# A change to a kernel

A Trainium2 kernel in raw Bass. Each change is traced through the code before it is run; then its result is given, and at the end why.

## The kernel

This version passes the check below. Parts that the changes do not touch are left out, as marked.

~~~python
from contextlib import ExitStack
import concourse.bass as bass
from concourse import mybir
ALU = mybir.AluOpType
ACT = mybir.ActivationFunctionType
AX_X = mybir.AxisListType.X
F32 = mybir.dt.float32
I32 = mybir.dt.int32
P = 128
LN_EPS = 1e-5
FP4_BLOCK = 16
FP4_MAGIC = 0.75 * 2.0**23
# ... lines 13 to 32 left out
):
    BATCH, SEQ, DM = x.shape
    DI = conv_w.shape[0]
    TAPS = conv_w.shape[2]
    N = A_log.shape[1]
    FF = w_gate.shape[0]
    HALF = SEQ // 2
    CH = HALF // P
    BLKS = DI // P
    DD = P // N
    QG = 4
    NT = P // DD
    IG = NT // QG
    FC = (FF + P - 1) // P
    FPAD = FC * P
    FREM = FF - (FC - 1) * P
# ... lines 49 to 52 left out
    FRONT, SCAN, GATE, EPI1, EPI2 = range(5)
# ... lines 54 to 65 left out
    with ExitStack() as ctx:
        def sb(name, shape, dt=F32):
            return ctx.enter_context(nc.sbuf_tensor(name, shape, dt))
        def sem(name):
            return ctx.enter_context(nc.semaphore(name))
# ... lines 71 to 74 left out
        minus_half = sb("minus_half", [P, CH])
# ... lines 76 to 82 left out
        columns = sb("columns", [P, 41])
# ... lines 84 to 90 left out
        x_main = sb("x_main", [P, BLKS, TAPS - 1 + SEQ])
        xc = sb("xc", [P, BLKS, HALF])
        Dx = sb("Dx", [P, BLKS, 2 * SEQ])
        x_tok = sb("x_tok", [P, 4 * CH, DI])
        gate_z = sb("gate_z", [P, BLKS, 2 * SEQ])
# ... lines 96 to 108 left out
        y_gated = sb("y_gated", [P, BLKS, SEQ])
        x_epi = sb("x_epi", [P, HALF])
        proj = sb("proj", [P, HALF])
        res = sb("res", [P, HALF])
        x1_ring = sb("x1_ring", [P, 2, HALF])
        x1qT = sb("x1qT", [P, HALF])
        out_sb = sb("out_sb", [P, CH, P])
        ff_ab = sb("ff_ab", [P, 2, CH, FPAD])
        ff_a = ff_ab[:, 0, :, :]
        ff_b = ff_ab[:, 1, :, :]
        ff_c = sb("ff_c", [P, CH, FF])
        hqT = sb("hqT", [P, CH, FPAD])
        ff_c_flat = ff_c[:, :, :].rearrange("p c m -> p (c m)")
        x1b = ff_c_flat[:, 0:HALF]
        res3 = ff_c_flat[:, HALF:2 * HALF]
        stats = sb("stats", [P, 3, CH, 6])
# ... lines 125 to 130 stand in the diff
        dbx_ps = ctx.enter_context(nc.psum_tensor("dbx_ps", [P, 2, 512], F32))
        y_ps = ctx.enter_context(nc.psum_tensor("y_ps", [P, 2, 512], F32))
        front_ps = ctx.enter_context(nc.psum_tensor("front_ps", [P, 2, 512], F32))
        epi_ps = ctx.enter_context(nc.psum_tensor("epi_ps", [P, 2, 512], F32))
# ... lines 135 to 140 left out
        FW = 2 * FC * P
        ffw_raw = dA[:, 0:2, :].rearrange("p a t -> p (a t)")[:, 0:FW + FF]
        ffw_t = dA[:, 2:4, :].rearrange("p a t -> p (a t)")[:, 0:FW + FF]
        ffw_m = hs[:, 0:2, :].rearrange("p a t -> p (a t)")[:, 0:FW + FF]
# ... lines 145 to 152 left out
        set_act = sem("set_act")
        ffw_pad = sem("ffw_pad")
        ffw_ready = sem("ffw_ready")
        ffw_pe = sem("ffw_pe")
# ... lines 157 to 162 stand in the diff
        dt_chain = sem("dt_chain")
        dt_ready = sem("dt_ready")
        Bdt_ready = sem("Bdt_ready")
        diag_ready = sem("diag_ready")
# ... lines 167 to 171 left out
        hc_ready = sem("hc_ready")
        summed = sem("summed")
        gated = sem("gated")
        epi1_filled = sem("epi1_filled")
# ... lines 176 to 181 stand in the diff
        s_ready = sem("s_ready")
        normed = [sem(f"normed{n}") for n in range(2)]
        x1q_ready = sem("x1q_ready")
        silu_ready = sem("silu_ready")
# ... lines 186 to 196 stand in the diff
                engine.wait_ge(signal, value)
                return
# ... lines 199 to 206 stand in the diff
                    with engine.Fori(s0, s1) as s:
                        body(s, parts)
        def half_at(f):
# ... lines 210 to 215 stand in the diff
            return b.unsqueeze(len(b.shape)).broadcast_to(list(like.shape))
        block = ctx.enter_context(nc.Block())
        @block.sync
        def _(sp):
            def load_x_front(f):
                sp.dma_start(x_front[:, :, :],
                             x_halves[:, bass.ds(f, 1), :, :].rearrange("p a c m -> p (a c) m")).then_inc(x_loaded, 16)
# ... lines 223 to 237 left out
            for n, w in enumerate((w_gate, w_up)):
# ... lines 239 to 241 left out
                sp.dma_start(ffw_raw[0:FREM, at + full:at + FC * P], w[full:FF, :]).then_inc(ffw_loaded, 16)
            sp.dma_start(ffw_raw[:, FW:FW + FF], w_down).then_inc(ffw_loaded, 16)
# ... lines 244 to 269 left out
        def _(pool):
            G = nc.gpsimd
            held = pool.alloc_register("held_pool")
            pool.reg_mov(held, 0)
            G.memset(ffw_raw[:, :], 0.0).then_inc(ffw_pad, 1)
            G.memset(ident[:, :], 0.0).then_inc(consts, 1)
            G.memset(ones[:, :], 1.0).then_inc(consts, 1)
            G.memset(sel_sum[:, :, :], 1.0).then_inc(consts, 1)
            G.memset(ones_row[:, :], 1.0).then_inc(consts, 1)
            G.memset(minus_half[:, :], -0.5).then_inc(consts, 1)
            G.memset(x_main[:, :, 0:TAPS - 1], 0.0).then_inc(consts, 1)
# ... lines 281 to 286 left out
            G.affine_select(out=sel_sum[:, :, :], in_=sel_sum[:, :, :], compare_op=ALU.is_ge, fill=0.0, base=N - 1,
                            pattern=[[-N * DD, IG], [N, 32]], channel_multiplier=-1).then_inc(consts, 1)
            pool.wait_ge(set_dve, SET_DVE)
            def softplus(f, stage):
                if stage == 0:
                    wait_apart(pool, sp_ready, f + 1, held)
                    G.tensor_scalar(sp_low[:, :], sp_exp[:, :], 1.0, -1.0, ALU.add, ALU.add).then_inc(dt_chain, 1)
                    pool.wait_ge(dt_chain, 3 * f + 1)
                    G.tensor_tensor(sp_low[:, :], sp_exp[:, :], sp_low[:, :], ALU.subtract).then_inc(dt_chain, 1)
                    pool.wait_ge(dt_chain, 3 * f + 2)
                    G.tensor_tensor(sp_low[:, :], sp_log[:, :], sp_low[:, :], ALU.add).then_inc(dt_chain, 1)
                    pool.wait_ge(dt_chain, 3 * f + 3)
                    G.tensor_tensor(dt_tok[:, :], sp_max[:, :], sp_low[:, :], ALU.add).then_inc(dt_ready, 1)
                if stage == 1:
                    pool.wait_ge(dt_ready, f + 1)
                    G.tensor_tensor(dt_diag[:, :, :], ident[:, :].unsqueeze(1).broadcast_to([P, CH, P]),
                                    dt_tok[:, :].unsqueeze(2).broadcast_to([P, CH, P]), ALU.mult)\
                        .then_inc(diag_ready, 1)
                    wait_apart(pool, dt_ready, f + 1, held)
                    G.tensor_tensor(Bdt_tok[:, bass.ds((f & 3) * CH, CH), :], ssm_tok[:, :, 0:N],
                                    dt_tok[:, :].unsqueeze(2).broadcast_to([P, CH, N]), ALU.mult)\
                        .then_inc(Bdt_ready, 1)
            def times_C(t, k):
                wait_apart(pool, scanned, DA_RING - 1 + 16 * t + k + 1, held)
                h = hs[:, k % H_RING, :]
                G.tensor_tensor(h, h, C_rep[:, bass.ds(batch_at(t), SEQ)], ALU.mult).then_inc(hc_ready, 1)
            def rsqrt(e, n):
# ... lines 314 to 319 stand in the diff
                    if stage == 0:
                        pool.wait_ge(normed[0], e + 1)
                    else:
                        pool.wait_ge(aff_chain, 2 * e + 1)
                    g = gamma_beta[:, stage:stage + 1, :].broadcast_to([P, CH, P])
                    G.tensor_tensor(r, r, g, [ALU.mult, ALU.add][stage]).then_inc(aff_chain, 1)
                else:
                    pool.wait_ge(aff_chain, 2 * e + 2)
                    G.tensor_tensor(res[:, :], res[:, :], x_epi[:, :], ALU.add).then_inc(s_ready, 1)
            def hidden_times_scale(e2):
                wait_apart(pool, epi2_chain, EPI2_ROUNDED * (e2 + 1) + (EPI2_LINKS - EPI2_ROUNDED) * e2, held)
                q = ff_a[:, :, 0:FF].rearrange("p c (g w) -> p c g w", w=FP4_BLOCK)
                G.tensor_tensor(ff_b[:, :, 0:FF].rearrange("p c (g w) -> p c g w", w=FP4_BLOCK), q,
                                to_blocks(scale[:, :], q), ALU.mult).then_inc(hq_ready, 1)
# ... lines 334 to 363 stand in the diff
            A.activation(A_neg[:, :], A_neg[:, :], ACT.Copy, scale=-1.0).then_inc(set_act, 1)
            act.wait_ge(set_act, 2)
            act.wait_ge(set_dve, SET_DVE)
            act.wait_ge(consts, 6)
            def in_b(n):
                return columns[:, 32 + n:33 + n]
            def filled(f, n):
                act.wait_ge(front_filled, 12 * f + n + 1)
                return front_ps[:, n % 2, :]
# ... lines 373 to 389 stand in the diff
                act.wait_ge(Bdt_ready, f)
                A.activation(ssm_tok[:, :, :],
                             filled(f, 7).rearrange("p (c w) -> p c w", c=CH)[:, :, 0:2 * N + 1], ACT.Copy)\
                    .then_inc(front_drained, 1)
                act.wait_ge(front_drained, 12 * f + 8)
                z = ssm_tok[:, :, 2 * N]
                A.activation(sp_max[:, :], z, ACT.Relu).then_inc(sp_chain, 1)
                A.activation(sp_exp[:, :], z, ACT.Abs).then_inc(sp_chain, 1)
            def drain_C(f):
                A.activation(C_rep[:, bass.ds(half_at(f), HALF)], filled(f, 8), ACT.Identity,
                             bias=C_b[:, 0:1]).then_inc(front_drained, 1)
            def exp_dt(f):
                act.wait_ge(sp_chain, 3 * f + 2)
                A.activation(sp_exp[:, :], sp_exp[:, :], ACT.Exp, scale=-1.0).then_inc(sp_chain, 1)
            def log_dt(f):
                act.wait_ge(sp_chain, 3 * f + 3)
                A.activation(sp_log[:, :], sp_exp[:, :], ACT.Ln, bias=1.0).then_inc(sp_ready, 1)
            def drain_x_tok(f, j):
                A.activation(x_tok[:, bass.ds((f & 3) * CH + 2 * j, 2), :],
                             filled(f, 9 + j).rearrange("p (c m) -> p c m", c=2), ACT.Copy).then_inc(front_drained, 1)
            def drain_dt(f):
                A.activation(dt_rep[:, bass.ds(half_at(f), HALF)], filled(f, 11), ACT.Copy)\
                    .then_inc(front_drained, 1)
            def exp_dA(t, k):
                if k == 0:
                    act.wait_ge(front_drained, 12 * (t & 14) + 24)
                act.wait_ge(scanned, 16 * t + k)
                i, q = k // QG, k % QG
                A.activation(dA[:, k % DA_RING, :], dt_rep[:, bass.ds(batch_at(t), SEQ)], ACT.Exp,
                             scale=A_neg[:, bass.ds((t & 1) * NT + q * IG + i, 1)]).then_inc(dA_ready, 1)
# ... lines 420 to 422 left out
            def drain_proj(e):
                A.activation(proj[:, :], epi1_bank(e, 0), ACT.Identity, bias=columns[:, 40:41])\
                    .then_inc(epi1_drained, 1)
            def drain_x1qT(e):
                A.activation(x1qT[:, :], epi1_bank(e, 2), ACT.Copy).then_inc(epi1_drained, 1)
            def drain_gate_up(e, c):
                act.wait_ge(epi1_filled, 7 * e + c + 4)
                A.activation(ff_ab[:, :, c, 0:FF], epi_ps[:, :, 0:FF], ACT.Copy).then_inc(epi1_drained, 1)
# ... lines 431 to 436 stand in the diff
            def body(s, parts):
                f, t, e, e2 = s, s - 2, s - 4, s - 5
# ... lines 439 to 486 stand in the diff
            held = dve.alloc_register("held_dve")
            dve.reg_mov(held, 0)
            done = [0]
# ... lines 490 to 496 left out
            put(V.tensor_copy(columns[:, :], dbx_ps[:, 1, 0:41]))
# ... lines 498 to 507 left out
            for n in range(BLKS):
# ... lines 509 to 511 left out
            for n in range(BLKS):
# ... lines 513 to 533 left out
            def quantise_ffn_weights():
# ... lines 535 to 554 left out
                V.memset(ff_ab[:, :, :, FF:FPAD], 0.0).then_inc(ffw_ready, 1)
            def place_ffn_weights():
                dve.wait_ge(ffw_pe, 1)
                V.tensor_copy(ffn_wT[:, 0:FF], epi_ps[:, 0, 0:FF]).then_inc(ffw_ready, 1)
                V.tensor_copy(ffn_wT[:, FF:2 * FF], epi_ps[:, 1, 0:FF]).then_inc(ffw_ready, 1)
                V.tensor_copy(down_wT[:, 0:FC - 1, :],
                              y_ps[:, 0, 0:(FC - 1) * P].rearrange("p (c m) -> p c m", m=P)).then_inc(ffw_ready, 1)
                V.tensor_copy(down_wT[0:FREM, FC - 1, :], y_ps[0:FREM, 1, 0:P]).then_inc(ffw_ready, 1)
            def times_x(t, k):
                if k == 0:
                    dve.wait_ge(Bdt_ready, (t & 14) + 2)
                    dve.wait_ge(front_drained, 12 * (t & 14) + 23)
# ... lines 567 to 569 left out
                v = x_tok[:, bass.ds((t & 2) * CH, 2 * CH), bass.ds((t & 1) * P + channel, DD)]
                b = Bdt_tok[:, bass.ds((t & 2) * CH, 2 * CH), :]
                V.tensor_tensor(dbx[:, k % 2, :, :].rearrange("p c (d n) -> p c d n", n=N),
                                v.unsqueeze(3).broadcast_to([P, 2 * CH, DD, N]),
                                b.unsqueeze(2).broadcast_to([P, 2 * CH, DD, N]), ALU.mult).then_inc(dbx_ready, 1)
            def scan(t, k, n):
                h, at = hs[:, k % H_RING, :], slice(n * 512, (n + 1) * 512)
                dve.wait_ge(dbx_placed, 32 * t + 2 * k + n + 1)
                if n == 0:
# ... lines 579 to 581 left out
                    V.tensor_tensor_scan(h[:, at], dA[:, k % DA_RING, at], dbx_ps[:, n, :], 0.0, ALU.mult, ALU.add)\
                        .then_inc(half_scanned, 1)
                else:
                    dve.wait_ge(half_scanned, 16 * t + k + 1)
                    V.tensor_tensor_scan(h[:, at], dA[:, k % DA_RING, at], dbx_ps[:, n, :], h[:, 511:512],
# ... lines 587 to 592 stand in the diff
                                y_ps[:, :, :].rearrange("p a t -> p (a t)"),
                                gate_z[:, bass.ds(t & 1, 1), bass.ds(batch_at(t), SEQ)].rearrange("p a t -> p (a t)"),
                                ALU.mult).then_inc(gated, 1)
            epi1_done, epi2_done = [0], [0]
            def after_epi1(e):
                dve.wait_ge(epi1_chain, EPI1_LINKS * e + epi1_done[0])
            def after_epi2(e2):
                dve.wait_ge(epi2_chain, EPI2_LINKS * e2 + epi2_done[0])
# ... lines 601 to 603 left out
            def done_epi2(ins):
                epi2_done[0] += 1
                ins.then_inc(epi2_chain, 1)
            def token_stats(n, r):
                for c in range(CH):
                    last = V.bn_stats(stats[:, n, c, :], r[:, c * P:(c + 1) * P])
                return last
            def token_moments(n):
                for c in range(CH):
# ... lines 613 to 618 stand in the diff
                for c in range(CH):
                    last = V.tensor_scalar(to[:, c * P:(c + 1) * P], r[:, c * P:(c + 1) * P], mv[:, n, c, 0:1],
                                           rstd[:, n, c:c + 1], ALU.subtract, ALU.mult)
                return last
            out_flat = out_sb[:, :, :].rearrange("p c m -> p (c m)")
            res_blocks = res[:, :].rearrange("p (g w) -> p g w", w=FP4_BLOCK)
            proj_blocks = proj[:, :].rearrange("p (g w) -> p g w", w=FP4_BLOCK)
            X1_BLOCKS = CH * DM // FP4_BLOCK
# ... lines 627 to 735 stand in the diff
                    dve.wait_ge(stored, 16 * e2)
                    normalise(e2, 2, res3, out_flat).then_inc(out_ready, 1)
            def epilogue(e, e2, parts, at):
                if parts[EPI2]:
                    epi2_stage(e2, at)
                if parts[EPI1]:
                    epi1_stage(e, at)
            def body(s, parts):
                t, e, e2 = s - 2, s - 4, s - 5
                epi1_done[0] = epi2_done[0] = 0
                if parts[SCAN]:
                    times_x(t, 0)
                for k in range(NT):
                    if parts[SCAN]:
                        if k + 1 < NT:
                            times_x(t, k + 1)
                    epilogue(e, e2, parts, k)
                    if parts[SCAN]:
                        scan(t, k, 0)
                    epilogue(e, e2, parts, k + 0.1)
                    if parts[SCAN]:
                        scan(t, k, 1)
                    if parts[GATE] and k == 1:
                        gate(t - 1, e, parts[EPI1])
# ... lines 760 to 767 stand in the diff
            pe.sem_inc(summed)
            pe.wait_ge(consts, 7)
            pe.wait_ge(w_loaded, 16 * 12)
            for n in range(4):
                last = T.transpose(dbx_ps[:, 0, n * P:(n + 1) * P], in_w_raw[:, n, :], ident[:, :])
            last.then_inc(set_pe, 1)
            T.transpose(dbx_ps[:, 1, 0:41], rows_raw[0:41, :], ident[0:41, 0:41])
            for n in range(BLKS):
                T.transpose(dbx_ps[:, 1, 64 + n * (2 * N + 1):64 + (n + 1) * (2 * N + 1)],
                            xproj_raw[:, n * P:(n + 1) * P], ident[0:2 * N + 1, 0:2 * N + 1])
                last = T.transpose(dbx_ps[:, 1, 256 + n * P:256 + (n + 1) * P], out_w_raw[:, n * P:(n + 1) * P],
                                   ident[:, :])
            last.then_inc(set_pe, 1)
# ... lines 781 to 785 left out
            def place_ffn_weights():
                pe.wait_ge(ffw_dve, FFW_LINKS)
                for n in range(2):
                    for c in range(FC):
                        w = P if c < FC - 1 else FREM
                        T.transpose(epi_ps[:, n, c * P:c * P + w], ffw_raw[0:w, (n * FC + c) * P:(n * FC + c + 1) * P],
                                    ident[0:w, 0:w])
                for c in range(FC):
                    w = P if c < FC - 1 else FREM
                    to = y_ps[:, 0, c * P:(c + 1) * P] if c < FC - 1 else y_ps[0:FREM, 1, 0:P]
                    last = T.transpose(to, ffw_raw[:, FW + c * P:FW + c * P + w], ident[:, :])
                last.then_inc(ffw_pe, 1)
                pe.wait_ge(ffw_ready, 6)
            def front_bank(f, n):
                pe.wait_ge(front_drained, 12 * f + max(n - 1, 0))
                return front_ps[:, n % 2, :]
            def x_transposed(f):
                pe.wait_ge(x_loaded, 16 * f + 16)
                to = front_bank(f, 0)
                for c in range(CH):
                    last = T.transpose(to[:, c * P:(c + 1) * P], x_front[:, c, :], ident[:, :])
                last.then_inc(front_filled, 1)
            def in_proj(f, n, m):
                to = front_bank(f, n)
                if n == 1:
                    pe.wait_ge(front_drained, 12 * f + 1)
                T.matmul(to, in_wT[:, m * P:(m + 1) * P], xT[:, :], start=True, stop=True).then_inc(front_filled, 1)
            def conv(f, n, m, part):
                if part == 0:
                    to = front_bank(f, n)
                else:
                    to = front_ps[:, n % 2, :]
                for tap in (2 * part, 2 * part + 1):
                    last = T.matmul(to, conv_diag[:, m, tap, :],
                                    x_main[:, m, bass.ds((f & 1) * HALF + tap, HALF)],
                                    start=(tap == 0), stop=(tap == TAPS - 1))
                if part == 1:
                    last.then_inc(front_filled, 1)
            def x_proj_C(f):
                to = front_bank(f, 8)
                for m in range(BLKS):
                    last = T.matmul(to, C_w[:, m, :], xc[:, m, :], start=(m == 0), stop=(m == BLKS - 1))
# ... lines 828 to 834 stand in the diff
                        T.matmul(o, xc[:, m, c * P:(c + 1) * P], xproj_T[:, m, :], start=(m == 0), stop=False)
                    last = T.matmul(o, ones_row[:, :], xproj_b[:, :], start=False, stop=True)
                last.then_inc(front_filled, 1)
            def xc_transposed(f, j):
                to = front_bank(f, 9 + j)
                for c in range(2):
                    for m in range(BLKS):
                        last = T.transpose(to[:, (c * BLKS + m) * P:(c * BLKS + m + 1) * P],
                                           xc[:, m, (2 * j + c) * P:(2 * j + c + 1) * P], ident[:, :])
                last.then_inc(front_filled, 1)
            def spread_dt(f):
                to = front_bank(f, 11)
                pe.wait_ge(diag_ready, f + 1)
                T.matmul(to, ones[:, :], dt_diag[:, :, :].rearrange("p c m -> p (c m)"), start=True, stop=True)\
                    .then_inc(front_filled, 1)
            def place_dbx(t, k):
                pe.wait_ge(dbx_ready, 16 * t + k + 1)
                for n in range(2):
# ... lines 853 to 856 left out
                    for c in range(CH):
                        last = T.transpose(dbx_ps[:, n, c * P:(c + 1) * P], dbx[:, k % 2, n * CH + c, :], ident[:, :])
                    last.then_inc(dbx_placed, 1)
# ... lines 860 to 866 left out
            def sum_states(t, i):
                pe.wait_ge(hc_ready, 16 * t + QG * (i + 1))
                for n in range(2):
                    for q in range(QG):
                        last = T.matmul(y_ps[32 * q:32 * q + 32, n, :], sel_sum[:, i, :],
# ... lines 872 to 874 left out
                last.then_inc(summed, 1)
            def out_proj(e):
                pe.wait_ge(epi1_drained, 6 * e)
                pe.wait_ge(gated, (e & 14) + 2)
                for m in range(BLKS):
                    last = T.matmul(epi_ps[:, 0, :], out_wT[:, m, :], y_gated[:, m, bass.ds((e & 1) * HALF, HALF)],
                                    start=(m == 0), stop=(m == BLKS - 1))
                last.then_inc(epi1_filled, 1)
            def to_tokens(e):
                pe.wait_ge(epi1_drained, 6 * e + 1)
                for c in range(CH):
                    last = T.transpose(epi_ps[:, 0, c * P:(c + 1) * P], proj[:, c * P:(c + 1) * P], ident[:, :])
                last.then_inc(epi1_filled, 1)
            def x1q_transposed(e):
                pe.wait_ge(x1q_ready, e + 1)
                for c in range(CH):
                    last = T.transpose(epi_ps[:, 0, c * P:(c + 1) * P], proj[:, c * P:(c + 1) * P], ident[:, :])
                last.then_inc(epi1_filled, 1)
            def gate_up(e, c):
                if c == 0:
                    pe.wait_ge(last_res_ready, e)
                pe.wait_ge(epi1_drained, 6 * e + 2 + c)
                for n in range(2):
                    last = T.matmul(epi_ps[:, n, 0:FF], x1qT[:, c * P:(c + 1) * P], ffn_wT[:, n * FF:(n + 1) * FF],
                                    start=True, stop=True)
                last.then_inc(epi1_filled, 1)
            def hq_transposed(e2, c):
                if c == 0:
                    pe.wait_ge(hq_ready, e2 + 1)
                    pe.wait_ge(last_res_ready, e2)
                pe.wait_ge(epi2_drained, 4 * e2 + c)
# ... lines 906 to 969 stand in the diff
        'L0_ffn_w_down']
def kernel(**inputs):
    import numpy as _np
# ... lines 973 to 986 left out
~~~

## The check

Each version is built for the chip and then run in the instruction-level simulator with its race detector on. The run must end, and the outputs must be finite and agree with the reference within bounds. A version can fail by a data race, a semaphore race, a deadlock, NaN or inf, wrong values, a read of memory that it has not written, or a refusal by the build. The simulator fills memory that was never written with NaN and refuses most reads of bytes that still belong to an earlier tile.

## Change 1, to the kernel above

~~~diff
--- before.py
+++ after.py
@@ -125,6 +125,7 @@
         mv = sb("mv", [P, 3, CH, 2])
         var_eps = sb("var_eps", [P, 3, CH])
         rstd = sb("rstd", [P, 3, CH])
+        minus_mean = sb("minus_mean", [P, 2, CH])
         amax = sb("amax", [P, CH * QF])
         scale = sb("scale", [P, CH * QF])
         inv = sb("inv", [P, CH * QF])
@@ -157,6 +158,7 @@
         ffw_dve = sem("ffw_dve")
         front_filled = sem("front_filled")
         front_drained = sem("front_drained")
+        z_ready = sem("z_ready")
         dx_ready = sem("dx_ready")
         sp_chain = sem("sp_chain")
         sp_ready = sem("sp_ready")
@@ -176,6 +178,7 @@
         epi1_drained = sem("epi1_drained")
         res_ready = sem("res_ready")
         var_ready = [sem(f"var_ready{n}") for n in range(3)]
+        rstd_chain = [sem(f"rstd_chain{n}") for n in range(2)]
         rstd_ready = [sem(f"rstd_ready{n}") for n in range(3)]
         epi1_chain = sem("epi1_chain")
         aff_chain = sem("aff_chain")
@@ -186,11 +189,12 @@
         epi2_filled = sem("epi2_filled")
         epi2_drained = sem("epi2_drained")
         epi2_chain = sem("epi2_chain")
+        hidden_ready = sem("hidden_ready")
         hq_ready = sem("hq_ready")
         last_res_ready = sem("last_res_ready")
         out_ready = sem("out_ready")
         SET_COLUMNS, SET_BIAS, SET_DVE = 1, 5, 17
-        EPI1_LINKS, EPI2_LINKS, EPI2_ROUNDED = 13, 12, 10
+        EPI1_LINKS, EPI2_LINKS, EPI2_ROUNDED = 13, 11, 9
         FFW_LINKS = 10 * -(-(FW + FF) // (4 * P))
         def wait_apart(engine, signal, value, held):
             if isinstance(value, int):
@@ -199,8 +203,10 @@
             engine.reg_mov(held, value)
             engine.wait_ge(set_dve, SET_DVE)
             engine.wait_ge(signal, held)
-        def steps(engine, body):
+        def steps(engine, body, before_scan=None):
             for s0, s1, parts in SEGMENTS:
+                if s0 == 2 and before_scan:
+                    before_scan()
                 if s1 == s0 + 1:
                     body(s0, parts)
                 else:
@@ -210,6 +216,8 @@
             return (f & 3) * HALF
         def batch_at(t):
             return (t & 2) * HALF
+        def x1_of(e):
+            return x1_ring[:, bass.ds(e & 1, 1), :].rearrange("p a t -> p (a t)")
         def to_blocks(b, like):
             if len(like.shape) == 4:
                 b = b.rearrange("p (c g) -> p c g", c=like.shape[1])
@@ -314,6 +322,17 @@
                 pool.wait_ge(var_ready[n], e + 1)
                 G.tensor_tensor(rstd[:, n, :], var_eps[:, n, :], minus_half[:, :], ALU.pow)\
                     .then_inc(rstd_ready[n], 1)
+            def rsqrt_and_shift(e, n):
+                pool.wait_ge(var_ready[n], e + 1)
+                G.tensor_tensor(rstd[:, n, :], var_eps[:, n, :], minus_half[:, :], ALU.pow)\
+                    .then_inc(rstd_chain[n], 1)
+                pool.wait_ge(rstd_chain[n], e + 1)
+                G.tensor_tensor(minus_mean[:, n, :], minus_mean[:, n, :], rstd[:, n, :], ALU.mult)\
+                    .then_inc(rstd_ready[n], 1)
+            def silu_times_up(e2):
+                pool.wait_ge(silu_ready, e2 + 1)
+                G.tensor_tensor(ff_a[:, :, 0:FF], ff_a[:, :, 0:FF], ff_b[:, :, 0:FF], ALU.mult)\
+                    .then_inc(hidden_ready, 1)
             def affine_residual(e, stage):
                 r = res[:, :].rearrange("p (c m) -> p c m", m=P)
                 if stage < 2:
@@ -334,30 +353,34 @@
             def body(s, parts):
                 f, t, e, e2 = s, s - 2, s - 4, s - 5
                 for k in range(NT):
+                    if parts[EPI1] and k == 6:
+                        rsqrt_and_shift(e, 0)
+                    if parts[EPI2]:
+                        if k == 3:
+                            silu_times_up(e2)
+                        if k == 8:
+                            hidden_times_scale(e2)
+                        if k == 15:
+                            rsqrt(e2, 2)
+                    if parts[SCAN]:
+                        times_C(t, k)
                     if parts[EPI1]:
-                        if k == 5:
-                            rsqrt(e, 0)
-                        if k == 6:
+                        if k == 7:
                             affine_residual(e, 0)
                             affine_residual(e, 1)
                             affine_residual(e, 2)
-                    if parts[EPI2] and k == 14:
-                        rsqrt(e2, 2)
-                    if parts[EPI2] and k == 6:
-                        hidden_times_scale(e2)
-                    if parts[SCAN]:
-                        times_C(t, k)
-                    if parts[EPI1] and k == 8:
-                        rsqrt(e, 1)
+                        if k == 9:
+                            rsqrt_and_shift(e, 1)
                     if parts[FRONT]:
-                        if k == 12:
+                        if k == 13:
                             softplus(f, 0)
-                        if k == 13:
                             softplus(f, 1)
             steps(pool, body)
         @block.scalar
         def _(act):
             A = nc.scalar
+            held = act.alloc_register("held_act")
+            act.reg_mov(held, 0)
             act.wait_ge(set_dve, SET_COLUMNS)
             A.activation(A_neg[:, :], columns[:, 0:32], ACT.Exp).then_inc(set_act, 1)
             act.wait_ge(set_act, 1)
@@ -373,17 +396,20 @@
             def drain_xT(f):
                 A.activation(xT[:, :], filled(f, 0), ACT.Copy).then_inc(front_drained, 1)
             def drain_main(f, n):
-                A.activation(x_main[:, n, bass.ds((f & 1) * HALF + TAPS - 1, HALF)], filled(f, 1 + n),
+                A.activation(x_main[:, n, bass.ds((f & 1) * HALF + TAPS - 1, HALF)], filled(f, 3 + n),
                              ACT.Identity, bias=in_b(n)).then_inc(front_drained, 1)
+            def drain_z(f, n):
+                A.activation(gate_z[:, n, bass.ds(half_at(f), HALF)], filled(f, 1 + n), ACT.Identity,
+                             bias=in_b(2 + n)).then_inc(front_drained, 1)
             def silu_front(f):
                 for n in range(BLKS):
-                    A.activation(xc[:, n, :], filled(f, 3 + n), ACT.Silu, bias=columns[:, 36 + n:37 + n])\
+                    A.activation(xc[:, n, :], filled(f, 5 + n), ACT.Silu, bias=columns[:, 36 + n:37 + n])\
                         .then_inc(front_drained, 1)
-                for n in range(BLKS):
-                    A.activation(gate_z[:, n, bass.ds(half_at(f), HALF)], filled(f, 5 + n), ACT.Silu,
-                                 bias=in_b(2 + n)).then_inc(front_drained, 1)
+                wait_apart(act, front_drained, 12 * f + 3, held)
+                z = gate_z[:, :, bass.ds(half_at(f), HALF)]
+                A.activation(z, z, ACT.Silu).then_inc(z_ready, 1)
             def D_times_x(f, n):
-                act.wait_ge(front_drained, 12 * f + 5)
+                act.wait_ge(front_drained, 12 * f + 7)
                 A.activation(Dx[:, n, bass.ds(half_at(f), HALF)], xc[:, n, :], ACT.Copy,
                              scale=columns[:, 38 + n:39 + n]).then_inc(dx_ready, 1)
             def drain_ssm(f):
@@ -431,6 +457,12 @@
             def silu_gate(e):
                 act.wait_ge(epi1_drained, 6 * e + 6)
                 A.activation(ff_a[:, :, 0:FF], ff_a[:, :, 0:FF], ACT.Silu).then_inc(silu_ready, 1)
+            def normalise(e, n, to):
+                wait_apart(act, rstd_ready[n], e + 1, held)
+                for c in range(CH):
+                    last = A.activation(to[:, c * P:(c + 1) * P], res[:, c * P:(c + 1) * P], ACT.Identity,
+                                        scale=rstd[:, n, c:c + 1], bias=minus_mean[:, n, c:c + 1])
+                last.then_inc(normed[n], 1)
             def drain_hqT(e2, c):
                 act.wait_ge(epi2_filled, 5 * e2 + c + 1)
                 A.activation(hqT[:, c, :], epi_ps[:, 1, 0:FPAD], ACT.Copy).then_inc(epi2_drained, 1)
@@ -439,48 +471,57 @@
                 for k in range(NT):
                     if parts[SCAN]:
                         exp_dA(t, k)
-                    if parts[EPI1] and k == 3:
-                        drain_proj(e)
                     if parts[EPI2]:
-                        if k < 2:
-                            drain_gate_up(e2, 2 + k)
-                        if k == 2:
+                        if k < 3:
+                            drain_gate_up(e2, 1 + k)
+                        if k == 3:
                             silu_gate(e2)
-                        if 8 <= k < 12:
-                            drain_hqT(e2, k - 8)
+                        if 9 <= k < 13:
+                            drain_hqT(e2, k - 9)
+                    if parts[EPI1]:
+                        if k == 4:
+                            drain_proj(e)
+                        if k == 7:
+                            normalise(e, 0, res)
+                        if k == 11:
+                            normalise(e, 1, x1_of(e))
                     if parts[FRONT]:
                         if k == 1:
                             drain_xT(f)
                         if k == 2:
-                            drain_main(f, 0)
-                        if k == 3:
-                            drain_main(f, 1)
-                        if k == 7:
                             if parts[GATE]:
                                 act.wait_ge(gated, t)
+                            drain_z(f, 0)
+                        if k == 3:
+                            drain_z(f, 1)
+                        if k == 4:
+                            drain_main(f, 0)
+                        if k == 5:
+                            drain_main(f, 1)
+                        if k == 8:
                             silu_front(f)
-                        if k == 8:
+                        if k == 9:
                             D_times_x(f, 0)
                             drain_ssm(f)
-                        if k == 9:
+                        if k == 10:
                             if parts[SCAN]:
                                 act.wait_ge(hc_ready, 16 * t)
                             drain_C(f)
                             D_times_x(f, 1)
-                        if k == 10:
+                        if k == 11:
                             drain_x_tok(f, 0)
                             exp_dt(f)
-                        if k == 11:
+                            log_dt(f)
+                        if k == 12:
                             drain_x_tok(f, 1)
-                            log_dt(f)
-                        if k == 14:
+                        if k == 15:
                             drain_dt(f)
                     if parts[EPI1]:
-                        if k == 13:
+                        if k == 14:
                             drain_x1qT(e)
-                        if k >= 14:
-                            drain_gate_up(e, k - 14)
-            steps(act, body)
+                        if k == 15:
+                            drain_gate_up(e, 0)
+            steps(act, body, lambda: act.wait_ge(ffw_pe, 1))
         @block.vector
         def _(dve):
             V = nc.vector
@@ -587,6 +628,7 @@
                                          ALU.mult, ALU.add).then_inc(scanned, 1)
             def gate(t, e, projected):
                 dve.wait_ge(summed, IG * t + IG + 1)
+                dve.wait_ge(z_ready, (t & 14) + 2)
                 if projected:
                     dve.wait_ge(epi1_filled, 7 * e + (e & 1))
                 V.tensor_tensor(y_gated[:, bass.ds(t & 1, 1), :].rearrange("p a t -> p (a t)"),
@@ -613,6 +655,8 @@
                     last = V.bn_aggr(mv[:, n, c, :], stats[:, n, c, :])
                 return last
             def variance(n):
+                if n < 2:
+                    V.tensor_scalar(minus_mean[:, n, :], mv[:, n, :, 0], -1.0, None, ALU.mult)
                 V.tensor_scalar(var_eps[:, n, :], mv[:, n, :, 1], LN_EPS, None, ALU.add).then_inc(var_ready[n], 1)
             def normalise(e, n, r, to):
                 dve.wait_ge(rstd_ready[n], e + 1)
@@ -627,109 +671,100 @@
             ff_h = ff_a[:, :, 0:FF]
             ff_m = ff_b[:, :, 0:FF]
             ff_blocks = ff_h.rearrange("p c (g w) -> p c g w", w=FP4_BLOCK)
-            def x1_of(e):
-                return x1_ring[:, bass.ds(e & 1, 1), :].rearrange("p a t -> p (a t)")
             def epi1_stage(e, at):
                 x1 = x1_of(e)
                 x1_blocks = x1.rearrange("p (g w) -> p g w", w=FP4_BLOCK)
-                if at == 4.0:
+                if at == 5.0:
                     dve.wait_ge(epi1_filled, 7 * e + 2)
                     dve.wait_ge(xe_loaded, 16 * e + 16)
                     V.tensor_tensor(res[:, :], epi_ps[:, 0, :], x_epi[:, :], ALU.add).then_inc(res_ready, 1)
-                if at == 4.1:
+                if at == 5.1:
                     dve.wait_ge(res_ready, e + 1)
                     done_epi1(token_stats(0, res))
-                if at == 4.2:
+                if at == 5.2:
                     wait_apart(dve, epi1_chain, EPI1_LINKS * e + epi1_done[0], held)
                     done_epi1(token_moments(0))
-                if at == 5.0:
+                if at == 6.0:
                     after_epi1(e)
                     variance(0)
-                if at == 6.0:
-                    normalise(e, 0, res, res).then_inc(normed[0], 1)
-                if at == 8.0:
+                if at == 9.0:
                     dve.wait_ge(s_ready, e + 1)
                     done_epi1(token_stats(1, res))
-                if at == 8.1:
+                if at == 9.1:
                     wait_apart(dve, epi1_chain, EPI1_LINKS * e + epi1_done[0], held)
                     done_epi1(token_moments(1))
-                if at == 8.2:
+                if at == 9.2:
                     after_epi1(e)
                     variance(1)
-                if at == 9.1:
-                    normalise(e, 1, res, x1).then_inc(normed[1], 1)
                 scales, invs = scale[:, 0:X1_BLOCKS], inv[:, 0:X1_BLOCKS]
-                if at == 9.2:
+                if at == 11.0:
                     wait_apart(dve, normed[1], e + 1, held)
                     done_epi1(amax_of(x1_blocks, X1_BLOCKS))
-                if at == 10.0:
+                if at == 11.1:
                     after_epi1(e)
                     done_epi1(scale_of(X1_BLOCKS))
-                if at == 10.1:
+                if at == 11.2:
                     after_epi1(e)
                     done_epi1(V.reciprocal(invs, scales))
                     after_epi1(e)
                     done_epi1(V.tensor_scalar(invs, invs, TIE_DOWN, None, ALU.mult))
-                if at == 10.2:
+                if at == 12.0:
                     after_epi1(e)
                     done_epi1(V.tensor_tensor(res_blocks, x1_blocks, to_blocks(invs, x1_blocks), ALU.mult))
-                if at == 11.0:
+                if at == 12.1:
                     after_epi1(e)
                     done_epi1(exponent_of(x1b, res[:, :]))
-                if at == 11.1:
+                if at == 12.2:
                     after_epi1(e)
                     done_epi1(step_of(x1b))
-                if at == 11.2:
+                if at == 13.0:
                     after_epi1(e)
                     done_epi1(V.tensor_tensor(x1qT[:, :], res[:, :], x1b, ALU.add))
-                if at == 12.0:
+                if at == 13.1:
                     after_epi1(e)
                     done_epi1(V.tensor_tensor(res[:, :], x1qT[:, :], x1b, ALU.subtract))
-                if at == 12.1:
+                if at == 13.2:
                     after_epi1(e)
                     V.tensor_tensor(proj_blocks, res_blocks, to_blocks(scales, res_blocks), ALU.mult)\
                         .then_inc(x1q_ready, 1)
             def epi2_stage(e2, at):
-                if at == 3.0:
-                    dve.wait_ge(silu_ready, e2 + 1)
-                    done_epi2(V.tensor_tensor(ff_h, ff_h, ff_m, ALU.mult))
-                if at == 3.1:
-                    after_epi2(e2)
+                if at == 5.0:
+                    dve.wait_ge(hidden_ready, e2 + 1)
                     done_epi2(amax_of(ff_blocks, CH * QF))
-                if at == 3.2:
+                if at == 5.1:
                     after_epi2(e2)
                     done_epi2(scale_of(CH * QF))
-                if at == 4.0:
+                if at == 5.2:
                     after_epi2(e2)
                     done_epi2(V.reciprocal(inv[:, :], scale[:, :]))
-                if at == 4.1:
+                if at == 5.2:
                     after_epi2(e2)
                     done_epi2(V.tensor_scalar(inv[:, :], inv[:, :], TIE_DOWN, None, ALU.mult))
-                if at == 4.2:
+                if at == 6.0:
                     after_epi2(e2)
                     done_epi2(V.tensor_tensor(ff_blocks, ff_blocks, to_blocks(inv[:, :], ff_blocks), ALU.mult))
-                if at == 5.0:
+                if at == 6.1:
                     after_epi2(e2)
                     done_epi2(exponent_of(ff_m, ff_h))
-                if at == 5.1:
+                if at == 6.2:
                     after_epi2(e2)
                     done_epi2(step_of(ff_m))
-                if at == 5.2:
+                if at == 7.0:
                     after_epi2(e2)
                     done_epi2(V.tensor_tensor(ff_c[:, :, :], ff_h, ff_m, ALU.add))
-                if at == 6.0:
+                if at == 7.1:
                     after_epi2(e2)
                     done_epi2(V.tensor_tensor(ff_h, ff_c[:, :, :], ff_m, ALU.subtract))
-                if at == 12.0:
+                if at == 14.0:
                     dve.wait_ge(epi2_filled, 5 * e2 + 5)
                     V.tensor_tensor(res3, epi_ps[:, 1, :], x1_of(e2), ALU.add).then_inc(last_res_ready, 1)
-                if at == 12.1:
+                if at == 14.1:
                     dve.wait_ge(last_res_ready, e2 + 1)
                     done_epi2(token_stats(2, res3))
-                if at == 12.2:
+                if at == 14.2:
                     wait_apart(dve, epi2_chain, EPI2_LINKS * e2 + epi2_done[0], held)
                     done_epi2(token_moments(2))
-                if at == 13.0:
+                if at == 15.0:
                     after_epi2(e2)
                     variance(2)
                 if at == 15.2:
@@ -760,8 +795,7 @@
                     epilogue(e, e2, parts, k + 0.2)
                 assert epi1_done[0] in (0, EPI1_LINKS) and epi2_done[0] in (0, EPI2_LINKS), (epi1_done, epi2_done)
             quantise_ffn_weights()
-            place_ffn_weights()
-            steps(dve, body)
+            steps(dve, body, place_ffn_weights)
         @block.tensor
         def _(pe):
             T = nc.tensor
@@ -828,7 +862,7 @@
                 last.then_inc(front_filled, 1)
             def x_proj_tok(f):
                 to = front_bank(f, 7)
-                pe.wait_ge(front_drained, 12 * f + 6)
+                pe.wait_ge(front_drained, 12 * f + 7)
                 for c in range(CH):
                     o = to[:, c * P:c * P + 2 * N + 1]
                     for m in range(BLKS):
@@ -906,64 +940,66 @@
                 for j in range(FC):
                     last = T.transpose(epi_ps[:, 1, j * P:(j + 1) * P], ff_b[:, c, j * P:(j + 1) * P], ident[:, :])
                 last.then_inc(epi2_filled, 1)
-            def down(e2):
-                pe.wait_ge(epi2_drained, 4 * e2 + 4)
-                for c in range(CH):
+            def down(e2, part):
+                if part == 0:
+                    pe.wait_ge(epi2_drained, 4 * e2 + 4)
+                for c in (2 * part, 2 * part + 1):
                     for j in range(FC):
                         last = T.matmul(epi_ps[:, 1, c * P:(c + 1) * P], hqT[:, c, j * P:(j + 1) * P],
                                         down_wT[:, j, :], start=(j == 0), stop=(j == FC - 1))
-                last.then_inc(epi2_filled, 1)
+                if part == 1:
+                    last.then_inc(epi2_filled, 1)
             def body(s, parts):
                 f, t, e, e2 = s, s - 2, s - 4, s - 5
                 for k in range(NT):
-                    if parts[EPI2] and k < 2:
-                        gate_up(e2, 2 + k)
                     if parts[SCAN]:
                         place_dbx(t, k)
                         if k == 3:
                             start_y(t)
                         if k >= 7 and k % QG == 3:
                             sum_states(t, k // QG - 1)
+                    if parts[EPI2] and k < 3:
+                        gate_up(e2, 1 + k)
                     if parts[FRONT]:
                         if k == 0:
                             x_transposed(f)
                         if k == 1:
-                            in_proj(f, 1, 0)
+                            in_proj(f, 1, 2)
                         if k == 2:
-                            in_proj(f, 2, 1)
-                        if 3 <= k < 7:
-                            conv(f, 3 + (k - 3) // 2, (k - 3) // 2, (k - 3) % 2)
-                        if k == 7:
-                            in_proj(f, 5, 2)
-                            in_proj(f, 6, 3)
-                        if k == 8:
+                            in_proj(f, 2, 3)
+                        if k == 3:
+                            in_proj(f, 3, 0)
+                        if k == 4:
+                            in_proj(f, 4, 1)
+                        if 5 <= k < 9:
+                            conv(f, 5 + (k - 5) // 2, (k - 5) // 2, (k - 5) % 2)
+                        if k == 9:
                             x_proj_tok(f)
-                        if k == 9:
+                        if k == 10:
                             x_proj_C(f)
-                        if k == 10:
+                        if k == 11:
                             xc_transposed(f, 0)
-                        if k == 11:
+                        if k == 12:
                             xc_transposed(f, 1)
-                        if k == 14:
+                        if k == 15:
                             spread_dt(f)
                     if parts[EPI1]:
-                        if k == 2:
+                        if k == 3:
                             out_proj(e)
-                        if k == 4:
+                        if k == 5:
                             to_tokens(e)
-                        if k == 13:
+                        if k == 14:
                             x1q_transposed(e)
-                        if k >= 14:
-                            gate_up(e, k - 14)
+                        if k == 15:
+                            gate_up(e, 0)
                     if parts[EPI2]:
-                        if 7 <= k < 11:
-                            hq_transposed(e2, k - 7)
-                        if k == 11:
-                            down(e2)
+                        if 9 <= k < 13:
+                            hq_transposed(e2, k - 9)
+                        if 13 <= k < 15:
+                            down(e2, k - 13)
                 if parts[SCAN]:
                     sum_states(t, IG - 1)
-            place_ffn_weights()
-            steps(pe, body)
+            steps(pe, body, place_ffn_weights)
 _INS = ['L0_attn_x', 'L0_attn_in_proj_w', 'L0_attn_in_proj_b', 'L0_attn_conv_w', 'L0_attn_conv_b',
         'L0_attn_x_proj_w', 'L0_attn_x_proj_b', 'L0_attn_A_log', 'L0_attn_D', 'L0_attn_out_proj_w',
         'L0_attn_out_proj_b', 'L0_attn_ln_gamma', 'L0_attn_ln_beta', 'L0_ffn_w_gate', 'L0_ffn_w_up',
~~~

### Trace

1. Hunks in order:
   - `minus_mean` `[P,2,CH]` and semaphores `z_ready`, `rstd_chain`, `hidden_ready` are added. `EPI2_LINKS` goes 12 to 11 and `EPI2_ROUNDED` 10 to 9.
   - `steps` gains `before_scan`, run when `s0 == 2`. `x1_of` moves to the shared scope.
   - Pool: `rsqrt_and_shift` and `silu_times_up` (`ff_a`, `ff_b`) are added, and slots are moved.
   - Scalar: `held_act`, `drain_z`, in-place `Silu` on `gate_z`, and `normalise` (`res`, `x1_ring`) are added. Bank indices n are renumbered, and `act.wait_ge(gated, t)` moves from k=7 to k=2.
   - Vector: `gate` also waits on `z_ready`. `variance` writes `minus_mean`, and the EPI stages shift later.
   - Tensor: the z projections come first, `out_proj` moves from k=2 to k=3, `to_tokens` from 4 to 5, and `down` is split. `place_ffn_weights` moves to `s0 == 2`.

2. Chain counts. EPI2 `done_epi2` calls: amax, scale, reciprocal, TIE_DOWN, mult, exponent, step, add, subtract = 9, which matches `EPI2_ROUNDED`. Stats and moments bring it to 11. EPI1: stats and moments twice (4), then amax through subtract (9), giving 13. Both asserts hold. `hidden_times_scale` waits 9(e2+1)+2·e2 = 11·e2+9, which is right.

3. Front renumbering. Drains in order: xT 1, z0 2, z1 3, main0 4, main1 5, xc0 6, xc1 7, ssm 8, C 9, x_tok 10 and 11, dt 12. Conv n=5 waits 12f+4, so main0 is in `x_main`. Conv n=6 waits 12f+5, so main1 is there. `x_proj_tok` waits 12f+7, so both halves of `xc` are written. `D_times_x` also waits 12f+7. The in-place Silu waits 12f+3, after both `drain_z`. No gap in these counts.

4. New names. `minus_mean` is written by `V.tensor_scalar(minus_mean[:, n, :], mv[:, n, :, 0], ...)` just before the instruction that increments `var_ready[n]`, on the same queue. Pool waits for `var_ready[n]`, then waits `rstd_chain[n]` before reading `rstd`. The Trainium skill, on PSUM, calls the vector queue strict FIFO, though by itself that settles issue rather than completion. `token_stats` likewise signals only on the last of its group and is accepted. The order of that one pair is therefore a residual doubt, not a demonstrated fault. Scalar reads `minus_mean` after `rstd_ready[n]`. All operands are in SBUF, which Pool can access.

5. `hidden_ready`: `silu_times_up` waits `silu_ready`, and amax waits `hidden_ready`, e2+1. The product in `ff_a` therefore has one writer before its reader. `silu_gate` waits epi1_drained 6e+6 (proj, x1qT, four gate_up), and the drains of c=1..3 stand at k=0..2 before it. That order is closed.

6. The `before_scan` move. Scalar waits `ffw_pe` before the first `exp_dA` can overwrite `dA`, which holds `ffw_raw`. PE places into `epi_ps` and `y_ps`, and then waits `ffw_ready` 6, while the front uses `front_ps`. Vector places before its first scan step. SEGMENTS is left out, so whether a segment starts exactly at 2 is not visible. No failure is shown here.

7. The moved `out_proj` and the unchanged gate. `gate` contains `if projected: dve.wait_ge(epi1_filled, 7 * e + (e & 1))`. For odd e it demands 7e+1, which is the increment of `out_proj(e)`. The reason is visible: `gate(t - 1, ...)` with t-1 = e+1 even rewrites block 0 of `y_gated`, which `out_proj(e)` still reads in half 1. The question is whether PE can reach `out_proj(e)` while Vector stands at this wait.

8. Vector's order in step s=5 (t=3, gate tile 2, e=1, e2=0). The body, untouched, issues `times_x(3,0)`. At k=0 it issues `times_x(3,1)`, then `scan(3,0,·)`. At k=1 it issues `times_x(3,2)`, `scan(3,1,·)`, and then `gate(2, 1, True)`. Before the gate, `dbx_ready` can reach at most 16·3+3 = 51. `times_x(3,3)` is issued at k=2, after the gate.

9. PE's order in the same step. At each k the first entry is `place_dbx(t, k)`, with `pe.wait_ge(dbx_ready, 16 * t + k + 1)`. At k=3 that is 16·3+4 = 52. `out_proj(e)` now stands under `if k == 3:`, behind that wait. PE waits are met in program order, so `out_proj(1)` is not issued before `dbx_ready` reaches 52.

10. The cycle: Vector waits `epi1_filled` ≥ 8. The eighth increment is `out_proj(1)`, since e=0 gives seven, its last three `gate_up` being issued in s=5 at k=0..2. `out_proj(1)` waits behind `place_dbx(3,3)`, which needs `dbx_ready` 52. That comes from `times_x(3,3)`, which is behind Vector's gate. Nothing else increments `epi1_filled` to 8 or `dbx_ready` to 52.

11. Could the earlier version have had the same cycle? There `out_proj` stood at k=2, behind `place_dbx(3,2)`, which needs 51. `times_x(3,2)` precedes the gate, so 51 is reachable. The slot k=2 was the last safe one, and the change passes it by one.

12. A second loop through the front, if FRONT is active at s=5. At k=3 PE runs `in_proj(f, 3, 0)` before `out_proj`, and it waits `front_drained` 12f+2, which is `drain_z(f,0)`. Scalar issues `drain_z(f,0)` at k=2 only after `act.wait_ge(gated, t)` = 3, which is `gate(2)`, the instruction held back in step 10. This closes a separate cycle through Scalar.

13. Does s=5 occur with SCAN, GATE and EPI1 together? SEGMENTS and the batch size are unseen. The buffers hold two batches (`gate_z` of 2·SEQ, `x_tok` of 4·CH, `t & 2`). Two batches already give four tiles, so t=3, tile 2 and e=1 exist. If a `Fori` runs these steps, the instruction order in the body is the same.

14. Even e: at s=4, e=0, the gate waits 0 and passes. Vector then proceeds to k=2, and `out_proj(0)` gets `gated` 2 from `gate(1)`. So the first stop is at the first odd e.

15. Remaining places. `down(e2, 0)` and `down(e2, 1)` cover c=0..3, with one increment of `epi2_filled`, so 5·e2+5 holds. The tensor `res3` add at 14.0 follows `down` at k=13 and 14. PE reaches k=14 after `place_dbx(t,14)`, whose `times_x` is issued at Vector's k=13, before 14.0. That wait is satisfiable, unlike the gate.

16. Weighing. The cycle of steps 8 to 10 is independent of timing and is met at s=5, with a second one in step 12. The only earlier doubt is the unsignalled `minus_mean` write, which has an accepted analogue. The forecast is a run that stops with Vector waiting on `epi1_filled` and PE on `dbx_ready`: a deadlock.

Verdict before the run: it deadlocks (chance of passing: 3 in 100).

### Result

The version deadlocked.

~~~text
DeadlockException: Deadlock detected!
simulate(): machine quiescent with 6 timeline(s) still parked — deadlock:
  Core 0: DVE waits for PE, PE waits for DVE.
  The program has branches, so an instruction said to be still to come may never run.
  Core 0: DVE is stuck at I-2576 (RegisterAlu): epi1_filled (Sem131) is 7 and must be >= 8. PE I-4939 (Matmult, kernel.py:932) adds 1 on each pass of its loop, and PE is stuck in that loop at I-4998; 30 more instructions would add to it.
  Core 0: PE is stuck at I-4998 (EventSemaphore, just before kernel.py:892): dbx_ready (Sem124) is 51 and must be >= 52. DVE I-2480 (TensorTensor, kernel.py:613) adds 1 on each pass of its loop, and DVE is stuck in that loop at I-2576; 31 more instructions would add to it.
  Core 0: SP is stuck at I-6012 (FusedRegOps, just before kernel.py:262): out_ready (Sem155) is 0 and must be >= 1. DVE I-3074 (TensorScalarPtr, kernel.py:664) would add 1, but comes 208 instructions after I-2576, where DVE is stuck; 4 more instructions would add to it.
  Core 0: PL is stuck at I-396 (TensorTensor, kernel.py:320): scanned (Sem127) is 53 and must be >= 54. DVE I-2530 (TensorScalarPtr, kernel.py:627) adds 1 on each pass of its loop, and DVE is stuck in that loop at I-2576; 31 more instructions would add to it.
  Core 0: ACT is stuck at I-1210 (RegisterAlu, just before kernel.py:402): gated (Sem130) is 2 and must be >= 3. DVE I-2574 (TensorTensor, kernel.py:634) would add 1, but comes 5 instructions after I-2576, where DVE is stuck; 2 more instructions would add to it.
~~~

## Trying a fix

Steps 9 and 10 found this: DVE holds in the gate at epi1_filled 7 of 8, and PE before `place_dbx(3, 3)` at dbx_ready 51 of 52. `out_proj(e)` needs slot k=2, ahead of both that wait and `in_proj(f, 3, 0)`; the gate's wait protects `y_gated` and must stay.

~~~diff
--- before.py
+++ after.py
@@ -985,5 +985,5 @@
                             spread_dt(f)
                     if parts[EPI1]:
-                        if k == 3:
+                        if k == 2:
                             out_proj(e)
                         if k == 5:
~~~

At k=2 the tensor queue needs only `dbx_ready` 51 and `front_drained` 12f+1. The new risk is `epi1_drained` 6e: its last increment is now `drain_gate_up(e2, 3)` at k=2. Its matmuls precede `out_proj(e)`, and Scalar issues the drain before its wait on `gated`, so no new cycle closes. No count or space changes. The later EPI2 slots have not yet run, so a hidden fault there remains the main doubt. Chance of passing: 88 in 100.

The patched version passed the check.

The run confirms that the deadlock is gone and that the later EPI2 slots pass; it was not run on a chip. The patch cures the fault and gives up the one-slot shift of `out_proj`: PE now waits in slot k=2 for that slot's `drain_gate_up(e2, 3)`. The forecast's "needs only" is false: `gate_up(e2, 3)` waits for `epi1_drained` 6·e2+5, and `out_proj(e)` also waits on `gated`. The check asked for no other edit.

## Why change 1 failed

Rule, from the code and the message: each engine passes its waits in program order, so what one engine's wait needs must not stand behind something that the waiting engine issues only later. The kernel before had the same gate wait; it was protected because `out_proj` at k=2 needed nothing from Vector beyond what Vector issues before the gate, the `times_x` calls included.

A chip would likely hang too (not run): the circle needs no special timing, and the Trainium skill, on debugging hangs, lists unsatisfiable semaphore waits as a cause.

The trace in hindsight. Steps 7 to 10 decided it, and their numbers recount.

One false wording: step 7 speaks of "the unchanged gate", but the diff adds `dve.wait_ge(z_ready, (t & 14) + 2)` to it. The `epi1_filled` line in it is unchanged.

Step 12's second circle is real in the code, and ACT was parked at its own part of it; PE stopped before reaching its part. The patched version lacks it, since `out_proj(e)` at k=2 precedes `in_proj(f, 3, 0)` at k=3.

Steps 6 and 13 rested on the left-out SEGMENTS; the run reached s=5 with SCAN, GATE, EPI1 and FRONT active. Step 16 calls the `minus_mean` write "the only earlier doubt", which is false: step 6 had also left open whether a segment starts at 2.

Step 4's doubt about `minus_mean` is settled for the check: Pool's wait on `var_ready[n]`, which the later Vector instruction increments, covers the write before it, and the patched version keeps the lines and passes; the pass by itself proves nothing about the chip.

To carry over. When an instruction moves to a later slot of one engine's loop, list the waits now in front of it and check that none of them needs, directly or through a third engine, anything that the other engine issues only after its own wait on that instruction. Here that means `out_proj` against `gate`, and the waits of `start_y` and of the front as well as `place_dbx`.
